# A change to a kernel

A Trainium2 kernel in raw Bass. Each change is traced through the code before it is run; then its result is given, and at the end why.

## The inputs

From the reference program:

~~~python
kernel_name = 'mk_adj_ffn_d1_adj_256_64fb1c'
~~~

The reference program's inputs, by name, type and shape:

~~~text
x: float32 [8, 2048, 256]
adj: int32 [8, 2048, 2048]
L0_gnn_W: float32 [512, 256]
L0_gnn_b: float32 [256]
L0_ffn_W_fx: float32 [512, 256]
L0_ffn_b_fx: float32 [512]
L0_ffn_W_x: float32 [512, 256]
L0_ffn_b_x: float32 [512]
L0_ffn_W_slice: float32 [64, 64]
L0_ffn_b_slice: float32 [64]
L0_ffn_temperature: float32 [1, 8, 1, 1]
L0_ffn_hy_in_w: float32 [1168, 512]
L0_ffn_hy_conv_w: float32 [640, 3]
L0_ffn_hy_conv_b: float32 [640]
L0_ffn_hy_dt_bias: float32 [8]
L0_ffn_hy_A_log: float32 [8]
L0_ffn_hy_D: float32 [8]
L0_ffn_hy_fcD_w: float32 [8, 512]
L0_ffn_hy_norm_w: float32 [512]
L0_ffn_hy_out_w: float32 [512, 512]
L0_ffn_out_w: float32 [256, 512]
L0_ffn_out_b: float32 [256]
~~~

## The kernel

This version passes the check below. Parts that the changes do not touch are left out, as marked.

~~~python
from contextlib import ExitStack
import concourse.bass as bass
from concourse import mybir
F32 = mybir.dt.float32
BF16 = mybir.dt.bfloat16
I32 = mybir.dt.int32
U32 = mybir.dt.uint32
ALU = mybir.AluOpType
ACT = mybir.ActivationFunctionType
AX_X = mybir.AxisListType.X
P = 128
B, N, C = 8, 2048, 256
# ... lines 13 to 17 left out
S = 25
TILES = N // P
PAIRS = TILES // 2
SEG = 8
NSEG = N // SEG
CAND = S + 1
TOP = 32
ROWS = N + 1
# ... lines 26 to 31 stand in the diff
            in_w_t, conv_w, conv_b, dt_bias, a_log, d_skip, fcd_t, norm_w, hyout_t, out_w_t, out_b, out):
    x_rows = x.rearrange("b n c -> (b n) c")
    out_rows = out.rearrange("b n c -> (b n) c")
    adj_rows = adj.rearrange("b n m -> (b n) m")
    tables = [nc.dram_tensor(f"normed_table{j}", (ROWS, C), F32, kind="Internal").ap() for j in range(2)]
    x2_rows = nc.dram_tensor("x2_rows", (B * N, C), F32, kind="Internal").ap()
    turned = nc.dram_tensor("turned_weights", (B * N, DI), F32, kind="Internal").ap()
    with ExitStack() as ctx:
        def sb(name, shape, dt=F32):
            return ctx.enter_context(nc.sbuf_tensor("sb_" + name, shape, dt))
        def sem(name):
            return ctx.enter_context(nc.semaphore(name))
# ... lines 44 to 47 left out
        eps_col = sb("eps_col", [P, 1])
        zeros = sb("zeros", [1, C])
# ... lines 50 to 57 left out
        wg = sb("gnn_w", [P, 4, C])
        wg_b = sb("gnn_b", [1, C])
# ... lines 60 to 77 left out
        w_out = sb("w_out", [P, 4, C])
        bout = sb("bout", [1, C])
        adj_t = sb("adj_t", [P, N], I32)
# ... lines 81 to 90 left out
        gathered = sb("gathered", [P, 2, S * C])
        agg = sb("agg", [P, C])
        agg_f = sb("agg_f", [P, C])
        x_t = sb("x_t", [P, 2, C])
        xn_t = sb("xn_t", [P, 2, C])
        h_t = sb("h_t", [P, 4, P])
        x2 = sb("x2", [P, 2, C])
        x2_back = sb("x2_back", [P, 2, C])
# ... lines 99 to 101 left out
        xn2 = sb("xn2", [P, 2, C])
# ... lines 103 to 112 left out
        out_t = sb("out_t", [P, 2, C])
        ln_x = sb("ln_x", [P, 2, C])
        ln_out = sb("ln_out", [P, 2, C])
# ... lines 116 to 140 left out
        y1 = u
        ss = sb("ss", [G, 1])
        rs = sb("rs", [G, 2])
        yg_t = u_t
        z_e, z_r, prod, bc_t, yg, ysq = (t[:, :] for t in (z_e, z_r, prod, bc_t, z_e, z_r))
# ... lines 146 to 151 stand in the diff
        swt_stored = [sem(f"swt_stored{s}") for s in range(2)]
        swcur_landed = [sem(f"swcur_landed{s}") for s in range(2)]
        x_landed = [sem(f"x_landed{s}") for s in range(2)]
        xn_landed = [sem(f"xn_landed{s}") for s in range(2)]
        lnx_landed = [sem(f"lnx_landed{s}") for s in range(2)]
        table_stored = [sem(f"table_stored{s}") for s in range(2)]
        zero_rows_stored = sem("zero_rows_stored")
        rows_gathered = [sem(f"rows_gathered{s}") for s in range(2)]
# ... lines 160 to 165 stand in the diff
        setup_psum = sem("setup_psum")
        setup_done = sem("setup_done")
        a_log_capped = sem("a_log_capped")
        neg_a_ready = sem("neg_a_ready")
        adj_used = sem("adj_used")
# ... lines 171 to 174 left out
        ln1_var_ready = sem("ln1_var_ready")
        ln1_rstd_ready = sem("ln1_rstd_ready")
        normed_ready = sem("normed_ready")
# ... lines 178 to 183 left out
        ln2_rstd_ready = sem("ln2_rstd_ready")
        x2_ready = sem("x2_ready")
        xn2_ready = sem("xn2_ready")
        xn2t_psum = sem("xn2t_psum")
        xn2t_ready = sem("xn2t_ready")
        logits_psum = sem("logits_psum")
        max_ready = sem("max_ready")
        masked = sem("masked")
        mask_step = sem("mask_step")
        bits_psum = sem("bits_psum")
        keys_ready = sem("keys_ready")
        norm_psum = sem("norm_psum")
        norm_used = sem("norm_used")
        exp_ready = sem("exp_ready")
        sw_ready = sem("sw_ready")
        swt_psum = sem("swt_psum")
        swt_kept = sem("swt_kept")
        swcur_free = sem("swcur_free")
        final_psum = sem("final_psum")
        out_ready = sem("out_ready")
# ... lines 204 to 208 left out
        ut_ready = sem("ut_ready")
        v_psum = sem("v_psum")
        zdt_psum = sem("zdt_psum")
        z_used = sem("z_used")
        scanned = sem("scanned")
        xs_copied = sem("xs_copied")
        mix3_psum = sem("mix3_psum")
        mix_half = sem("mix_half")
        sums_opened = sem("sums_opened")
        v3_ready = sem("v3_ready")
        softplus_parts = sem("softplus_parts")
        log_decay_ready = sem("log_decay_ready")
        decay_ready = sem("decay_ready")
        conv_psum = sem("conv_psum")
        conv_exp = sem("conv_exp")
        xbc_ready = sem("xbc_ready")
        spread_psum = sem("spread_psum")
# ... lines 226 to 241 left out
        def exists(m):
            return not isinstance(m, int) or 0 <= m < TOTAL
        def pairs(eng, b, start, pair, *flags):
            if start < PAIRS - 3:
                with eng.Fori(start, PAIRS - 2) as i:
# ... lines 247 to 249 left out
            pair(b, PAIRS - 2, 2, *flags)
            pair(b, PAIRS - 1, 0, *flags)
        def over_batches(eng, pair):
            pair(0, 0, 1, False, False)
            pairs(eng, 0, 1, pair, False, False)
            for i in range(MIX_PAIRS):
                pair(1, i, 1, False, True)
            pairs(eng, 1, MIX_PAIRS, pair, True, False)
            with eng.Fori(2, B - 1) as b:
                for i in range(MIX_PAIRS):
                    pair(b, i, 1, True, True)
                pairs(eng, b, MIX_PAIRS, pair, True, False)
            for i in range(PAIRS):
                pair(B - 1, i, 0, True, i < MIX_PAIRS)
        def over_batches_by_table(eng, pair):
            pair(0, 0, 1, False, 0)
            pairs(eng, 0, 1, pair, False, 0)
            with eng.Fori(0, MIX_PAIRS) as i:
                pair(1, i, 1, False, 1)
            pairs(eng, 1, MIX_PAIRS, pair, True, 1)
            with eng.Fori(0, (B - 4) // 2) as j:
                for own in range(2):
                    pairs(eng, 2 * j + 2 + own, 0, pair, True, own)
            pairs(eng, B - 2, 0, pair, True, 0)
            with eng.Fori(0, PAIRS - 3) as i:
# ... lines 275 to 303 stand in the diff
            sp.dma_start(rtemp[:, :], temperature.partition_broadcast(P)).then_inc(slices_landed, 16)
            for j in range(2):
                sp.dma_start(b_slice2[0:1, j * G:(j + 1) * G], b_slice).then_inc(slices_landed, 16)
            sp.dma_start(bx_col[:, :], b_x).then_inc(slices_landed, 16)
            chunks = "(m p) c -> p m c"
            for dst, src in (
# ... lines 310 to 323 left out
                (fcd[:, :, :], fcd_t.rearrange(chunks, p=P)),
                (normw[:, :], norm_w),
                (w_hyout[:, 0:2, :], hyout_t[0:2 * P].rearrange(chunks, p=P)),
                (w_hyout[:, 2:4, :], hyout_t[2 * P:].rearrange(chunks, p=P)),
                (w_out[:, :, :], out_w_t.rearrange(chunks, p=P)),
# ... lines 329 to 337 stand in the diff
                sp.dma_start(sw_cur[:, s, :], turned[bass.ds(m * P, P), :]).then_inc(swcur_landed[s], 16)
                sp.wait_ge(out_ready, m + 1)
                sp.wait_ge(x2_stored[s], 16 * loads + 16)
                sp.dma_start(x2_back[:, s, :], x2_rows[bass.ds(m * P, P), :]).then_inc(x2_landed[s], 16)
            def store_finished(m, s):
                sp.wait_ge(out_ready, m + 3)
                sp.dma_start(out_rows[bass.ds(m * P, P), :], out_t[:, s, :]).then_inc(out_stored[s], 16)
            def pair(b, i, prepare, finish, own):
                p = b * PAIRS + i
                for s in range(2):
                    n = 2 * p + s
                    sp.wait_ge(xn_free, n + 1)
                    sp.wait_ge(table_stored[s], 16 * (p + 2))
                    sp.dma_start(xn_t[:, s, :], tables[own][bass.ds((2 * i + s) * P, P), :]).then_inc(xn_landed[s], 16)
                    if exists(n + 1):
                        sp.wait_ge(x_free, n + 1)
                        sp.dma_start(x_t[:, 1 - s, :], x_rows[bass.ds((n + 1) * P, P), :]
                                     ).then_inc(x_landed[1 - s], 16)
                    for slot, q in to_normalise(p, s, prepare):
# ... lines 357 to 364 stand in the diff
                        sp.dma_start(tables[1 - own][bass.ds(row, P), :], ln_out[:, slot, :]
# ... lines 366 to 380 stand in the diff
            with sp.Fori(first // 2, TOTAL // 2 - 1) as q:
                for s in range(2):
                    load_to_finish(2 * q + 2 + s, s, q + 2)
                    store_finished(2 * q + s, s)
            for s in range(2):
                store_finished(TOTAL - 2 + s, s)
            for s in range(2):
                sp.wait_ge(out_stored[s], 16 * (TOTAL // 2 + 1))
                sp.wait_ge(table_stored[s], 16 * (TOTAL // 2 + 1))
                sp.wait_ge(swt_stored[s], 16 * (TOTAL // 2 + 1))
                sp.wait_ge(x2_stored[s], 16 * (TOTAL // 2 + 1))
            sp.wait_ge(zero_rows_stored, 32)
        @block.gpsimd
        def _(pool):
            steps = [0]
            def stepped(ins):
                steps[0] += 1
                ins.then_inc(const_step, 1)
            def wait_steps():
                pool.wait_ge(const_step, steps[0])
# ... lines 401 to 406 left out
            stepped(pool.memset(eps_col[:, :], LN_EPS))
# ... lines 408 to 430 left out
            diagonal(head_sel[32:64, :, G:P], 0, [[-1, H], [0, G]])
            diagonal(head_of_row[32:64, :], 0, [[-1, H]])
            wait_steps()
            for h in range(H):
                stepped(pool.tensor_tensor(delta[:, h, :], ident[:, 0:G], ident[:, G:P], ALU.add))
# ... lines 436 to 441 stand in the diff
                    n = 2 * p + s
                    pool.wait_ge(table_stored[0], 16 * (PAIRS * (b + 1) + 1))
                    pool.wait_ge(table_stored[1], 16 * (PAIRS * (b + 1) + 1))
                    pool.wait_ge(gather_free, n + 1)
                    pool.wait_ge(indices_ready, n + 1)
                    pool.sem_inc(gathers_begun, 1)
                    for k in range(S):
                        pool.indirect_dma_start(
                            out=gathered[:, s, k * C:(k + 1) * C], out_offset=None, in_=tables[own],
                            in_offset=bass.IndirectOffsetOnAxis(ap=indices[:, s, k:k + 1], axis=0),
# ... lines 452 to 454 left out
        def _(v):
            def ln1_stats(s, loads):
                v.wait_ge(lnx_landed[s], 16 * loads)
                v.bn_stats(stats1[:, s, :], ln_x[:, s, :])
                v.drain()
                v.bn_aggr(mv1[:, s, :], stats1[:, s, :]).then_inc(ln1_var_ready, 1)
            def make_keys(m):
                v.wait_ge(bits_psum, m + 1)
                v.scalar_tensor_tensor(out=keys[:, :], in0=bank[7][:, C:2 * C], scalar=0.0, in1=seg_base[:, :],
                                       op0=ALU.is_gt, op1=ALU.mult)
                v.drain()
                v.tensor_tensor(keys[:, :], keys[:, :], bank[7][:, C:2 * C], ALU.add).then_inc(keys_ready, 1)
            def top32(*jobs):
                for r in range(TOP // 8):
                    v.drain()
                    for best, values in jobs:
                        v.max(best[:, 8 * r:8 * r + 8], values)
                    if r < TOP // 8 - 1:
                        v.drain()
# ... lines 474 to 477 left out
            def unpack_segments():
                v.drain()
                v.tensor_copy(top_int[:, :], top_keys[:, :])
                v.drain()
# ... lines 482 to 484 left out
                v.drain()
                v.tensor_tensor(cand[:, :, :], top_base[:, 0:CAND].unsqueeze(2).to_broadcast([P, CAND, SEG]),
                                bit_index[:, :].unsqueeze(1).to_broadcast([P, CAND, SEG]), ALU.subtract)
                v.drain()
                v.scalar_tensor_tensor(out=cand[:, :, :].rearrange("p s e -> p (s e)"),
                                       in0=cand_bit[:, :, :].rearrange("p s e -> p (s e)"), scalar=0.0,
                                       in1=cand[:, :, :].rearrange("p s e -> p (s e)"),
                                       op0=ALU.is_gt, op1=ALU.mult)
            def table_indices(s):
                v.tensor_scalar(indices[:, s, 0:S], first[:, 0:S], -1.0, float(N), ALU.mult, ALU.add
                                ).then_inc(indices_ready, 1)
            def maximum_floor(s):
                v.tensor_scalar(floor[:, s:s + 1], first[:, S:S + 1], 0.0, -BIG, ALU.is_gt, ALU.mult)
# ... lines 498 to 503 left out
            v.drain()
            v.sem_inc(dve_consts, 1)
            v.sem_inc(gather_free, 2)
            v.sem_inc(x_free, 1)
            v.sem_inc(swt_kept, 2)
            v.sem_inc(out_ready, 2)
# ... lines 510 to 518 stand in the diff
                top32(by_segment)
                unpack_segments()
                if m < 3:
                    top32(by_column)
                if m < 2:
# ... lines 524 to 533 stand in the diff
            v.reciprocal(rtemp[:, :], rtemp[:, :])
            v.drain()
            for k in range(2):
                v.wait_ge(setup_psum, k + 1)
                v.tensor_tensor(wlog[:, k, :].rearrange("p (h g) -> p h g", h=H),
                                bank[3 + k][:, :].rearrange("p (h g) -> p h g", h=H),
                                rtemp[:, :].unsqueeze(2).to_broadcast([P, H, G]), ALU.mult)
            v.wait_ge(setup_psum, 3)
            v.tensor_tensor(blog[:, :].rearrange("p (h g) -> p h g", h=H),
                            bank[5][0:1, :].rearrange("p (h g) -> p h g", h=H),
                            rtemp[0:1, :].unsqueeze(2).to_broadcast([1, H, G]), ALU.mult)
            v.wait_ge(weights_landed, 16 * N_WEIGHTS)
            v.tensor_scalar(neg_a[:, :], neg_a[:, :], 88.0, None, ALU.min).then_inc(a_log_capped, 1)
            for k in range(4):
                v.tensor_scalar(w_hyout[:, k, :], w_hyout[:, k, :], normw[:, k:k + 1], None, ALU.mult)
            v.wait_ge(neg_a_ready, 1)
            v.tensor_scalar(neg_a[:, :], neg_a[:, :], -1.0, None, ALU.mult)
            v.drain()
            v.sem_inc(setup_done, 1)
            def finish_tile(m, s, q):
                v.wait_ge(x2_landed[s], 16 * (q + 1))
                v.wait_ge(out_stored[s], 16 * (q + 1))
                v.wait_ge(final_psum, m + 1)
                v.tensor_tensor(out_t[:, s, :], x2_back[:, s, :], bank[7][:, 0:C], ALU.add).then_inc(out_ready, 1)
            def head_maxima(m):
                v.wait_ge(logits_psum, m + 1)
                v.tensor_reduce(head_max[:, :], bank[5][:, :].rearrange("p (h g) -> p h g", h=H), AX_X, ALU.max)
                v.drain()
                v.tensor_scalar(head_neg[:, :], head_max[:, :], -1.0, None, ALU.mult).then_inc(max_ready, 1)
            def slice_weights(m):
                v.wait_ge(exp_ready, m + 1)
                v.reciprocal(head_rec[:, :], head_sum[:, :])
                v.drain()
                v.tensor_tensor(sw[:, :].rearrange("p (h g) -> p h g", h=H),
                                expo[:, :].rearrange("p (h g) -> p h g", h=H),
                                head_rec[:, :].unsqueeze(2).to_broadcast([P, H, G]), ALU.mult
# ... lines 570 to 573 left out
            def pair(b, i, prepare, finish, mixing):
                p = b * PAIRS + i
                for s in range(2):
                    n = 2 * p + s
                    v.wait_ge(rows_gathered[s], 16 * S * (p + 1))
                    if exists(n + 2):
                        table_indices(s)
                    v.tensor_reduce(agg[:, :], gathered[:, s, :].rearrange("p (k c) -> p c k", k=S), AX_X, ALU.max
                                    ).then_inc(gather_free, 1)
                    v.drain()
                    v.tensor_scalar(agg_f[:, :], agg[:, :], floor[:, s:s + 1], None, ALU.max).then_inc(agg_ready, 1)
                    if mixing:
                        mix_steps(b, i, s, 0)
                    if exists(n - 1):
                        head_maxima(n - 1)
                    for slot, q in to_normalise(p, s, prepare):
                        ln1_stats(slot, q + 1)
                    if exists(n + 4):
                        make_keys(n + 4)
                    if exists(n + 2):
                        maximum_floor(s)
                    if exists(n + 4):
                        top32(by_segment, by_column)
                    elif exists(n + 3):
                        top32(by_column)
                    if mixing:
                        mix_steps(b, i, s, 1)
                    if exists(n - 1):
                        slice_weights(n - 1)
                    v.wait_ge(x_landed[s], 16 * (p + 1))
                    v.wait_ge(x2_stored[s], 16 * (p + 1))
                    v.wait_ge(gnn_psum, n + 1)
                    v.scalar_tensor_tensor(out=x2[:, s, :], in0=bank[4][:, 0:C], scalar=0.0, in1=x_t[:, s, :],
                                           op0=ALU.max, op1=ALU.add).then_inc(x2_ready, 1)
                    v.drain()
                    v.bn_stats(stats2[:, :], x2[:, s, :]).then_inc(x_free, 1)
                    v.drain()
# ... lines 611 to 622 stand in the diff
                v.drain()
                v.memset(norm_sum[:, :], 0.0)
                v.wait_ge(sums_psum, done)
                v.tensor_copy(tok_sum[:, 1, :], bank[1][:, :]).then_inc(sums_copied, 1)
            def slice_tokens(done):
# ... lines 628 to 630 left out
                v.tensor_tensor(u[:, :].rearrange(by_head, h=H), bfx[:, :].rearrange(by_head, h=H),
                                bank[6][0:G, 0:H].unsqueeze(2).to_broadcast([G, H, HP]), ALU.mult)
                v.drain()
                v.reciprocal(rden[:, :], den[:, :])
                v.tensor_tensor(u[:, :], u[:, :], bank[2][0:G, :], ALU.add)
                v.drain()
                v.tensor_tensor(u[:, :].rearrange(by_head, h=H), u[:, :].rearrange(by_head, h=H),
                                rden[:, :].unsqueeze(2).to_broadcast([G, H, HP]), ALU.mult).then_inc(u_ready, 1)
            def conv_taps(done):
                v.wait_ge(v_psum, done)
                taps = conv_bc[:, :].rearrange("p (c k) -> p k c", k=K3)
                for k in range(K3):
                    v.tensor_tensor(v3[:, k, 0:DI], bank[2][0:G, :], taps[:, k, 0:DI], ALU.mult)
                    last = v.tensor_tensor(v3[:, k, DI:CONV], bank[6][0:G, 0:2 * NS], taps[:, k, DI:CONV], ALU.mult)
                last.then_inc(v3_ready, 1)
            def decays(done):
# ... lines 647 to 650 left out
                v.drain()
                v.tensor_copy(dt_blocks[0:32, 0:G], dt_v[0:32, :])
                v.tensor_copy(dt_blocks[32:64, G:P], dt_v[32:64, :])
                v.tensor_scalar(log_decay[:, :], dt_v[:, :], neg_a[:, 0:1], None, ALU.mult)
                v.reciprocal(z_r, z_r)
                v.drain()
                v.memset(log_decay[:, 0:1], -1e30).then_inc(log_decay_ready, 1)
                v.tensor_tensor(z_r, z_r, bank[2][0:G, :], ALU.mult).then_inc(z_used, 1)
            def conv_silu(done):
                v.wait_ge(conv_exp, done)
                v.tensor_scalar(xbc[:, :], xbc[:, :], 1.0, None, ALU.add)
                v.drain()
                v.reciprocal(xbc[:, :], xbc[:, :])
                v.drain()
                v.tensor_tensor(xbc[:, 0:DI], xbc[:, 0:DI], bank[2][:, :], ALU.mult)
                v.tensor_tensor(xbc[:, DI:CONV], xbc[:, DI:CONV], bank[6][:, 0:2 * NS], ALU.mult
                                ).then_inc(xbc_ready, 1)
            def scan_decays(done):
                v.wait_ge(spread_psum, done)
                v.tensor_tensor_scan(prod, bank[2][:, :], delta[:, :, :].rearrange("p h t -> p (h t)"),
                                     0.0, ALU.mult, ALU.add).then_inc(scanned, 1)
            def mixing_weights(done):
# ... lines 673 to 677 left out
                v.drain()
                v.tensor_tensor(prod3, prod3, gram[:, :].unsqueeze(1).to_broadcast([P, H, G]), ALU.mult)
                v.drain()
                v.tensor_tensor(w_mix[0:G, :, 1:G], prod3[0:G, :, 0:G - 1],
                                dt_col[0:G].unsqueeze(2).to_broadcast([G, H, G - 1]), ALU.mult)
                v.tensor_tensor(w_mix[G:P, :, 0:G - 1], prod3[G:P, :, G - 2::-1],
                                dt_col[G:P].unsqueeze(2).to_broadcast([G, H, G - 1]), ALU.mult
                                ).then_inc(wmix_ready, 1)
            def gate(done):
                v.wait_ge(y_psum, done)
                v.tensor_tensor(y1[:, :].rearrange("p (h c) -> p h c", h=H),
                                xbc[0:G, 0:DI].rearrange("p (h c) -> p h c", h=H),
                                bank[6][0:G, 400:400 + H].unsqueeze(2).to_broadcast([G, H, HP]), ALU.mult)
                v.drain()
                v.tensor_tensor(y1[:, :], y1[:, :], bank[2][0:G, :], ALU.add)
                v.drain()
                v.tensor_tensor(yg, y1[:, :], z_r, ALU.mult)
                v.drain()
                v.tensor_tensor_reduce(out=ysq, in0=yg, in1=yg, scale=1.0, scalar=0.0,
                                       op0=ALU.mult, op1=ALU.add, accum_out=ss[:, :]).then_inc(ss_ready, 1)
            def divide_by_root(done):
                v.wait_ge(rs_ready, done)
                v.tensor_scalar(yg, yg, rs[:, 1:2], None, ALU.mult).then_inc(yg_ready, 1)
# ... lines 701 to 705 left out
            def keep_mix(done):
                v.wait_ge(mix_psum, done)
                v.tensor_copy(mix[:, 2, :], bank[6][:, 0:C])
                v.wait_ge(mix3_psum, done)
                v.tensor_copy(mix[:, 3, :], bank[2][:, 0:C]).then_inc(mix_ready, 1)
            steps = {(1, 0): (copy_sums,), (1, 2): (slice_tokens,), (2, 2): (conv_taps,), (4, 0): (decays,),
                     (5, 0): (conv_silu,), (5, 2): (scan_decays,), (6, 1): (mixing_weights,), (7, 0): (gate,),
                     (7, 1): (divide_by_root,), (8, 1): (pair_outputs,), (9, 2): (keep_mix,)}
            def mix_steps(b, i, s, point):
                for step in steps.get((2 * i + s, point), ()):
                    step(b)
            over_batches(v, pair)
# ... lines 718 to 729 stand in the diff
        @block.scalar
        def _(act):
            def normalise(dst, src, mv, part, ready):
                nc.scalar.activation(part[:, 0:1], mv[:, 1:2], ACT.Ln, bias=eps_col[:, 0:1])
                nc.scalar.activation(part[:, 2:3], mv[:, 0:1], ACT.Copy, scale=-1.0)
                act.drain()
                nc.scalar.activation(part[:, 1:2], part[:, 0:1], ACT.Exp, scale=-0.5)
                act.drain()
                nc.scalar.activation(part[:, 3:4], part[:, 2:3], ACT.Identity, scale=part[:, 1:2])
                act.drain()
                nc.scalar.activation(dst, src, ACT.Identity, scale=part[:, 1:2], bias=part[:, 3:4]
                                     ).then_inc(ready, 1)
            def normalise1(m, s, q):
                act.wait_ge(table_stored[s], 16 * (q + 1))
                act.wait_ge(ln1_var_ready, m + 1)
                normalise(ln_out[:, s, :], ln_x[:, s, :], mv1[:, s, :], rstd1, normed_ready)
            def make_mask(m):
                act.wait_ge(adj_landed, 16 * (m + 1))
                if not isinstance(m, int) or m > 0:
                    act.wait_ge(bits_psum, m)
                nc.scalar.activation(mask[:, :], adj_t[:, :], ACT.Sign).then_inc(adj_used, 1)
                act.drain()
                nc.scalar.activation(mask[:, :], mask[:, :], ACT.Square).then_inc(masked, 1)
            def exponentials(m):
                act.wait_ge(max_ready, m + 1)
                for h in range(H):
                    cols = slice(h * G, (h + 1) * G)
                    last = nc.scalar.activation(expo[:, cols], bank[5][:, cols], ACT.Exp, bias=head_neg[:, h:h + 1],
                                                accum_out=head_sum[:, h:h + 1])
                last.then_inc(exp_ready, 1)
            def keep_turned(m, s, q):
                act.wait_ge(swt_stored[s], 16 * (q + 1))
                act.wait_ge(swt_psum, m + 1)
                nc.scalar.activation(swt_out[:, s, :], bank[3][:, :], ACT.Copy).then_inc(swt_kept, 1)
                act.wait_ge(swt_kept, m + 3)
# ... lines 765 to 775 stand in the diff
            def pair(b, i, prepare, finish, mixing):
                p = b * PAIRS + i
                for s in range(2):
                    n = 2 * p + s
                    if mixing:
                        mix_steps(b, i, s, 0)
                    if exists(n - 1):
                        exponentials(n - 1)
                    for slot, q in to_normalise(p, s, prepare):
                        normalise1(2 * q + slot, slot, q)
# ... lines 786 to 788 left out
                    if exists(n + 5):
                        make_mask(n + 5)
                    if mixing:
                        mix_steps(b, i, s, 1)
                    if exists(n - 1):
# ... lines 794 to 797 left out
                    nc.scalar.activation(xn2_t[:, :, :], bank[4][:, C:2 * C].rearrange("p (m c) -> p m c", m=2),
                                         ACT.Copy).then_inc(xn2t_ready, 1)
                    if mixing and (2 * i + s, 2) in steps:
                        act.wait_ge(norm_used, n + 1)
                        mix_steps(b, i, s, 2)
# ... lines 803 to 809 left out
            def softplus(done):
                act.wait_ge(zdt_psum, done)
                nc.scalar.activation(dt_y[0:32, :], bank[6][0:32, P:P + G], ACT.Identity, bias=dt_b[0:32, 0:1])
                nc.scalar.activation(dt_y[32:64, :], bank[6][32:64, P:P + G][:, ::-1], ACT.Identity,
                                     bias=dt_b[32:64, 0:1])
                act.drain()
                nc.scalar.activation(dt_a[:, :], dt_y[:, :], ACT.Abs)
                nc.scalar.activation(z_e, bank[2][0:G, :], ACT.Exp, scale=-1.0)
                act.drain()
                nc.scalar.activation(dt_a[:, :], dt_a[:, :], ACT.Exp, scale=-1.0)
                act.drain()
                nc.scalar.activation(dt_l[:, :], dt_a[:, :], ACT.Ln, bias=ones_col[0:G, 0:1]
                                     ).then_inc(softplus_parts, 1)
            def exp_decays(done):
                act.wait_ge(log_decay_ready, done)
                nc.scalar.activation(decay[:, :], log_decay[:, :], ACT.Exp).then_inc(decay_ready, 1)
            def conv_exps(done):
                act.wait_ge(conv_psum, done)
                nc.scalar.activation(xbc[:, 0:DI], bank[2][:, :], ACT.Exp, scale=-1.0)
                nc.scalar.activation(xbc[:, DI:CONV], bank[6][:, 0:2 * NS], ACT.Exp, scale=-1.0
# ... lines 830 to 837 left out
            def root_mean_square(done):
                act.wait_ge(ss_ready, done)
                nc.scalar.activation(rs[:, 0:1], ss[:, :], ACT.Ln, scale=1.0 / DI, bias=eps_col[0:G, 0:1])
                act.drain()
                nc.scalar.activation(rs[:, 1:2], rs[:, 0:1], ACT.Exp, scale=-0.5).then_inc(rs_ready, 1)
# ... lines 843 to 850 left out
            steps = {(1, 0): (copy_sums,), (2, 0): (copy_u,), (3, 2): (softplus,), (4, 2): (exp_decays, conv_exps),
                     (5, 2): (copy_bc,), (6, 1): (copy_xs,), (7, 0): (root_mean_square,), (7, 2): (copy_yg,),
                     (9, 2): (keep_mix,)}
            def mix_steps(b, i, s, point):
                for step in steps.get((2 * i + s, point), ()):
                    step(b)
            over_batches(act, pair)
            exponentials(TOTAL - 1)
            keep_turned(TOTAL - 1, 1, TOTAL // 2 - 1)
            act.wait_ge(norm_used, TOTAL + 1)
            for at in sorted(steps):
                if keep_mix in steps[at]:
                    act.wait_ge(swcur_free, TOTAL - TILES + 2)
                for step in steps[at]:
                    step(B)
        @block.tensor
        def _(pe):
# ... lines 868 to 874 left out
            def finish_tile(m, s, loads, mixes):
                pe.wait_ge(mix_ready, mixes)
                pe.wait_ge(swcur_landed[s], 16 * loads)
                for k in range(4):
                    last = mm(bank[7][:, 0:C], sw_cur[:, s, k * P:(k + 1) * P], mix[:, k, :],
                              start=(k == 0), stop=False)
                last.then_inc(swcur_free, 1)
                mm(bank[7][:, 0:C], ones[:, :], bout[:, :], start=False, stop=True).then_inc(final_psum, 1)
            def pack_bits(m):
                pe.wait_ge(masked, m + 1)
                if not isinstance(m, int) or m > 0:
                    pe.wait_ge(keys_ready, m)
                columns = mask[:, :].rearrange("p (g e) -> p e g", e=SEG)
                for e in range(SEG):
                    last = mm(bank[7][:, C:2 * C], pack[:, e, :], columns[:, e, :], start=(e == 0), stop=(e == SEG - 1))
                last.then_inc(bits_psum, 1)
            def add_slices(m, s):
# ... lines 892 to 897 left out
                    last = mm(bank[6][:, 508 + k:509 + k], sw[:, k * P:(k + 1) * P], ones_col[:, :],
                              start=True, stop=True)
                last.then_inc(norm_psum, 1)
                for k in range(2):
                    mm(bank[k][:, :], xn2[:, s, k * P:(k + 1) * P], sw[:, :], start=False, stop=False,
# ... lines 903 to 908 stand in the diff
                    last = mm(bank[3 + k][:, m * P:(m + 1) * P], w_x_raw[:, m, k * P:(k + 1) * P], slice_pair[:, :],
                              start=True, stop=True)
                last.then_inc(setup_psum, 1)
            for m in range(4):
# ... lines 913 to 919 stand in the diff
            pe.sem_inc(swcur_free, 2)
            pe.sem_inc(xn_free, 2)
            pe.wait_ge(setup_done, 1)
            pe.wait_ge(weights_landed, 16 * N_WEIGHTS)
            def pair(b, i, prepare, finish, mixing):
                p = b * PAIRS + i
                for s in range(2):
# ... lines 927 to 933 left out
                    if mixing and (2 * i + s, 0) in steps:
                        pe.wait_ge(norm_used, n)
                        mix_steps(b, i, s, 0)
                    pe.wait_ge(agg_ready, n + 1)
                    for k in range(2):
                        last = nc.tensor.transpose(bank[3][:, (2 + k) * P:(3 + k) * P], agg_f[:, k * P:(k + 1) * P],
                                                   ident[:, :])
                    last.then_inc(h_psum, 1)
                    pe.wait_ge(h_ready, n + 1)
# ... lines 943 to 956 stand in the diff
                        add_slices(n - 1, 1 - s)
                    pe.wait_ge(xn2_ready, n + 1)
                    for k in range(2):
                        last = nc.tensor.transpose(bank[4][:, C + k * P:C + (k + 1) * P],
                                                   xn2[:, s, k * P:(k + 1) * P], ident[:, :])
                    last.then_inc(xn2t_psum, 1)
                    pe.wait_ge(xn2t_ready, n + 1)
                    for k in range(2):
                        mm(bank[5][:, :], xn2_t[:, k, :], wlog[:, k, :], start=(k == 0), stop=False)
                    mm(bank[5][:, :], ones[:, :], blog[:, :], start=False, stop=True).then_inc(logits_psum, 1)
# ... lines 967 to 972 stand in the diff
                              stop=True, skip_group_check=True)
                last.then_inc(sums_psum, 1)
            def slice_tokens(done):
                pe.wait_ge(sums_copied, 2 * done)
                open_sums()
                for h in range(H):
                    cols = slice(h * HP, (h + 1) * HP)
# ... lines 980 to 1048 left out
            def make_mix(done):
                pe.wait_ge(ot_ready, done)
                for m in range(3):
                    dst = bank[2][:, m * C:(m + 1) * C] if m < 2 else bank[6][:, 0:C]
                    last = mm(dst, ot_pair[:, m, :], w_out[:, m, :], start=True, stop=True)
                last.then_inc(mix_psum, 1)
            def end_mix(done):
                pe.wait_ge(mix_half, done)
                mm(bank[2][:, 0:C], ot_pair[:, 3, :], w_out[:, 3, :], start=True, stop=True).then_inc(mix3_psum, 1)
            steps = {(0, 2): (close_sums,), (1, 1): (slice_tokens,), (2, 0): (turn_tokens,), (2, 1): (project_xbc,),
                     (3, 0): (project_gate,), (4, 1): (convolve,), (5, 1): (spread,), (6, 0): (correlate,),
                     (6, 2): (outputs,), (7, 1): (turn_outputs,), (8, 0): (project_out,), (9, 0): (make_mix,),
                     (9, 2): (end_mix,)}
            def mix_steps(b, i, s, point):
                for step in steps.get((2 * i + s, point), ()):
                    step(b)
# ... lines 1065 to 1077 stand in the diff
                    finish_tile(2 * q + s, s, q + 1, B)
def kernel(x, adj, L0_gnn_W, L0_gnn_b, L0_ffn_W_fx, L0_ffn_b_fx, L0_ffn_W_x, L0_ffn_b_x, L0_ffn_W_slice,
           L0_ffn_b_slice, L0_ffn_temperature, L0_ffn_hy_in_w, L0_ffn_hy_conv_w, L0_ffn_hy_conv_b,
           L0_ffn_hy_dt_bias, L0_ffn_hy_A_log, L0_ffn_hy_D, L0_ffn_hy_fcD_w, L0_ffn_hy_norm_w,
           L0_ffn_hy_out_w, L0_ffn_out_w, L0_ffn_out_b):
# ... lines 1083 to 1103 left out
    args["out"] = nc.dram_tensor("out_x", (B, N, C), F32, kind="ExternalOutput").ap()
# ... lines 1105 to 1107 left out
~~~

## The check

Each version is built for the chip and then run in the instruction-level simulator with its race detector on. The run must end, and the outputs must be finite and agree with the reference within bounds. A version can fail by a data race, a semaphore race, a deadlock, NaN or inf, wrong values, a read of memory that it has not written, or a refusal by the build. The simulator fills memory that was never written with NaN and refuses most reads of bytes that still belong to an earlier tile.

## Change 1, to the kernel above

~~~diff
--- before.py
+++ after.py
@@ -26,6 +26,8 @@
 LN_EPS = 1e-5
 BIG = 3.0e38
 TOTAL = B * TILES
+CHUNK = 4
+CATCH_UP = TOTAL - TILES // 3 - 1
 MIX_PAIRS = 5
 LAG = TILES + 2 * MIX_PAIRS
 def adj_ffn(nc, x, adj, gnn_w, gnn_b, wfx_t, b_fx, w_x, b_x, wslice_t, b_slice, temperature,
@@ -146,6 +148,12 @@
         ot_pair = sb("ot_pair", [P, 4, P])
         mix = sb("mix", [P, 4, C])
         w_x_raw = mix[:, :, :]
+        first_x = gathered[:, 0, 0:TILES * C].rearrange("p (m c) -> p m c", m=TILES)
+        first_stats = gathered[:, 1, 0:TILES * 6].rearrange("p (m c) -> p m c", m=TILES)
+        first_mv = gathered[:, 1, TILES * 6:TILES * 8].rearrange("p (m c) -> p m c", m=TILES)
+        first_rstd = gathered[:, 1, TILES * 8:TILES * 9]
+        first_x_landed = sem("first_x_landed")
+        first_table_stored = sem("first_table_stored")
         adj_landed = sem("adj_landed")
         x2_stored = [sem(f"x2_stored{s}") for s in range(2)]
         x2_landed = [sem(f"x2_landed{s}") for s in range(2)]
@@ -160,6 +168,9 @@
         out_stored = [sem(f"out_stored{s}") for s in range(2)]
         weights_landed = sem("weights_landed")
         slices_landed = sem("slices_landed")
+        first_var_ready = sem("first_var_ready")
+        first_rstd_ready = sem("first_rstd_ready")
+        first_normed = sem("first_normed")
         consts_ready = sem("consts_ready")
         const_step = sem("const_step")
         dve_consts = sem("dve_consts")
@@ -275,29 +286,36 @@
                 pair(B - 1, i, 0, True, 1)
             for i in range(PAIRS - 3, PAIRS):
                 pair(B - 1, i, 0, True, 1)
+        def to_finish(n, p, s):
+            if isinstance(n, int) and n >= CATCH_UP:
+                start = CATCH_UP - LAG + 3 * (n - CATCH_UP)
+                return [(m, m % 2, m // 2) for m in range(start, min(start + 3, TOTAL - TILES))]
+            return [(n - LAG, s, p - LAG // 2)]
         def to_normalise(p, s, prepare):
             if prepare == 2:
                 return [(slot, p + PAIRS + s) for slot in range(2)]
             return [(s, p + PAIRS)] if prepare else []
         @block.sync
         def _(sp):
-            for s in range(2):
-                sp.dma_start(ln_x[:, s, :], x_rows[s * P:(s + 1) * P, :]).then_inc(lnx_landed[s], 16)
+            for k in range(TILES // CHUNK):
+                rows = slice(k * CHUNK * P, (k + 1) * CHUNK * P)
+                sp.dma_start(first_x[:, k * CHUNK:(k + 1) * CHUNK, :], x_rows[rows, :].rearrange("(m p) c -> p m c", p=P)
+                             ).then_inc(first_x_landed, 16)
             sp.dma_start(adj_t[:, :], adj_rows[0:P, :]).then_inc(adj_landed, 16)
-            with sp.Fori(0, PAIRS - 1) as i:
-                for s in range(2):
-                    m = 2 * i + s
-                    sp.wait_ge(normed_ready, m + 1)
-                    sp.dma_start(tables[0][bass.ds(m * P, P), :], ln_out[:, s, :]).then_inc(table_stored[s], 16)
-                    sp.dma_start(ln_x[:, s, :], x_rows[bass.ds((m + 2) * P, P), :]).then_inc(lnx_landed[s], 16)
-            for s in range(2):
-                m = TILES - 2 + s
-                sp.wait_ge(normed_ready, m + 1)
-                sp.dma_start(tables[0][m * P:(m + 1) * P, :], ln_out[:, s, :]).then_inc(table_stored[s], 16)
-            sp.dma_start(x_t[:, 0, :], x_rows[0:P, :]).then_inc(x_landed[0], 16)
             sp.wait_ge(dve_consts, 1)
             for j in range(2):
                 sp.dma_start(tables[j][N:ROWS, :], zeros[:, :]).then_inc(zero_rows_stored, 16)
+            sp.dma_start(x_t[:, 0, :], x_rows[0:P, :]).then_inc(x_landed[0], 16)
+            def load_adjacency(m):
+                sp.wait_ge(adj_used, m)
+                sp.dma_start(adj_t[:, :], adj_rows[m * P:(m + 1) * P, :]).then_inc(adj_landed, 16)
+            load_adjacency(1)
+            for k in range(TILES // CHUNK):
+                rows = slice(k * CHUNK * P, (k + 1) * CHUNK * P)
+                sp.wait_ge(first_normed, k + 1)
+                sp.dma_start(tables[0][rows, :].rearrange("(m p) c -> p m c", p=P), first_x[:, k * CHUNK:(k + 1) * CHUNK, :]
+                             ).then_inc(first_table_stored, 16)
+            load_adjacency(2)
             sp.dma_start(slice_pair[0:G, 0:G], wslice_t).then_inc(slices_landed, 16)
             sp.dma_start(slice_pair[G:P, G:P], wslice_t).then_inc(slices_landed, 16)
             sp.dma_start(w_x_raw, w_x.rearrange("(m p) c -> p m c", p=P)).then_inc(slices_landed, 16)
@@ -329,9 +347,9 @@
                 (bout[:, :], out_b),
             ):
                 sp.dma_start(dst, src).then_inc(weights_landed, 16)
-            for m in range(1, 6):
-                sp.wait_ge(adj_used, m)
-                sp.dma_start(adj_t[:, :], adj_rows[m * P:(m + 1) * P, :]).then_inc(adj_landed, 16)
+            for m in range(3, 6):
+                load_adjacency(m)
+            sp.wait_ge(first_table_stored, 16 * TILES // CHUNK)
             def load_to_finish(m, s, loads):
                 sp.wait_ge(swcur_free, m + 1)
                 sp.wait_ge(swt_stored[s], 16 * loads + 16)
@@ -357,8 +375,9 @@
                         sp.wait_ge(normed_ready, 2 * q + slot - 1)
                         sp.dma_start(ln_x[:, slot, :], x_rows[bass.ds((2 * q + slot) * P, P), :]
                                      ).then_inc(lnx_landed[slot], 16)
-                    if finish:
-                        load_to_finish(n - LAG, s, p - LAG // 2 + 1)
+                    ending = to_finish(n, p, s) if finish else []
+                    for m, slot, q in ending[:2]:
+                        load_to_finish(m, slot, q + 1)
                     for slot, q in to_normalise(p, s, prepare):
                         row = (2 * i + s if prepare == 1 else 2 * (i + s) + slot) * P
                         sp.wait_ge(normed_ready, 2 * q + slot + 1)
@@ -366,15 +385,16 @@
                                      ).then_inc(table_stored[slot], 16)
                     sp.wait_ge(x2_ready, n + 1)
                     sp.dma_start(x2_rows[bass.ds(n * P, P), :], x2[:, s, :]).then_inc(x2_stored[s], 16)
-                    if finish:
-                        store_finished(n - LAG, s)
+                    for m, slot, q in ending[:1]:
+                        store_finished(m, slot)
                     if exists(n + 6):
                         sp.wait_ge(adj_used, n + 6)
                         sp.dma_start(adj_t[:, :], adj_rows[bass.ds((n + 6) * P, P), :]).then_inc(adj_landed, 16)
+                    for m, slot, q in ending[2:]:
+                        load_to_finish(m, slot, q + 1)
+                    for m, slot, q in ending[1:]:
+                        store_finished(m, slot)
             over_batches_by_table(sp, pair)
-            for m in range(TOTAL - LAG, TOTAL - TILES):
-                load_to_finish(m, m % 2, m // 2 + 1)
-                store_finished(m, m % 2)
             first = TOTAL - TILES
             for s in range(2):
                 load_to_finish(first + s, s, first // 2 + 1)
@@ -436,6 +456,7 @@
             wait_steps()
             pool.sem_inc(consts_ready, 1)
             pool.wait_ge(zero_rows_stored, 32)
+            pool.wait_ge(first_table_stored, 16 * TILES // CHUNK)
             def pair(b, i, prepare, finish, own):
                 p = b * PAIRS + i
                 for s in range(2):
@@ -510,9 +531,27 @@
             v.sem_inc(norm_used, 1)
             for s in range(2):
                 v.sem_inc(table_stored[s], 16)
+                v.sem_inc(table_stored[s], 16 * PAIRS)
+                v.sem_inc(lnx_landed[s], 16 * PAIRS)
                 v.sem_inc(swt_stored[s], 16)
                 v.sem_inc(x2_stored[s], 16)
                 v.sem_inc(out_stored[s], 16)
+            v.sem_inc(ln1_var_ready, TILES)
+            v.sem_inc(normed_ready, TILES)
+            for m in range(TILES):
+                if m % CHUNK == 0:
+                    v.wait_ge(first_x_landed, 16 * (m // CHUNK + 1))
+                v.bn_stats(first_stats[:, m, :], first_x[:, m, :])
+            v.drain()
+            for m in range(TILES):
+                last = v.bn_aggr(first_mv[:, m, :], first_stats[:, m, :])
+            last.then_inc(first_var_ready, 1)
+            v.wait_ge(first_rstd_ready, 1)
+            for m in range(TILES):
+                last = v.tensor_scalar(first_x[:, m, :], first_x[:, m, :], first_mv[:, m, 0:1], first_rstd[:, m:m + 1],
+                                       ALU.subtract, ALU.mult)
+                if m % CHUNK == CHUNK - 1:
+                    last.then_inc(first_normed, 1)
             v.wait_ge(consts_ready, 1)
             for m in range(4):
                 make_keys(m)
@@ -524,10 +563,6 @@
                     v.drain()
                     table_indices(m)
                     maximum_floor(m)
-                if m == 0:
-                    with v.Fori(0, PAIRS) as i:
-                        for s in range(2):
-                            ln1_stats(s, i + 1)
             v.wait_ge(slices_landed, 16 * N_SLICE_LOADS)
             v.tensor_scalar(rtemp[:, :], rtemp[:, :], 1e-6, None, ALU.max)
             v.drain()
@@ -611,12 +646,15 @@
                     v.bn_aggr(mv2[:, :], stats2[:, :]).then_inc(ln2_var_ready, 1)
                     if exists(n + 4):
                         unpack_segments()
-                    if finish and exists(n - LAG):
-                        finish_tile(n - LAG, s, p - LAG // 2)
+                    ending = to_finish(n, p, s) if finish else []
+                    for m, slot, q in ending[:1]:
+                        finish_tile(m, slot, q)
                     if exists(n - 1):
                         add_norm(n - 1)
                     if mixing:
                         mix_steps(b, i, s, 2)
+                    for m, slot, q in ending[1:]:
+                        finish_tile(m, slot, q)
             def copy_sums(done):
                 v.drain()
                 v.tensor_copy(snorm[:, :], norm_sum[:, :])
@@ -718,12 +756,9 @@
             head_maxima(TOTAL - 1)
             slice_weights(TOTAL - 1)
             add_norm(TOTAL - 1)
-            for i in range(MIX_PAIRS):
-                for s in range(2):
-                    mix_steps(B, i, s, 0)
-                    mix_steps(B, i, s, 1)
-                    finish_tile(TOTAL - LAG + 2 * i + s, s, (TOTAL - LAG) // 2 + i)
-                    mix_steps(B, i, s, 2)
+            for at in sorted(steps):
+                for step in steps[at]:
+                    step(B)
             with v.Fori((TOTAL - TILES) // 2, TOTAL // 2) as q:
                 for s in range(2):
                     finish_tile(2 * q + s, s, q)
@@ -765,11 +800,11 @@
                 act.dma_start(turned[bass.ds(m * P, P), :], swt_out[:, s, :]).then_inc(swt_stored[s], 16)
             act.preload_act_table_set("natural_log_exp_and_others")
             act.wait_ge(consts_ready, 1)
-            make_mask(0)
-            with act.Fori(0, PAIRS) as i:
-                for s in range(2):
-                    normalise1(2 * i + s, s, i)
-            for m in range(1, 5):
+            act.wait_ge(first_var_ready, 1)
+            nc.scalar.activation(first_rstd, first_mv[:, :, 1], ACT.Ln, bias=eps_col[:, 0:1])
+            act.drain()
+            nc.scalar.activation(first_rstd, first_rstd, ACT.Exp, scale=-0.5).then_inc(first_rstd_ready, 1)
+            for m in range(5):
                 make_mask(m)
             act.wait_ge(a_log_capped, 1)
             nc.scalar.activation(neg_a[:, :], neg_a[:, :], ACT.Exp).then_inc(neg_a_ready, 1)
@@ -903,6 +938,7 @@
                        skip_group_check=True)
             pe.wait_ge(consts_ready, 1)
             pack_bits(0)
+            pack_bits(1)
             pe.wait_ge(slices_landed, 16 * N_SLICE_LOADS)
             for k in range(2):
                 for m in range(4):
@@ -913,7 +949,7 @@
                 mm(bank[5][0:1, m * P:(m + 1) * P], bx_col[:, m:m + 1], slice_pair[:, :], start=True, stop=False)
                 last = mm(bank[5][0:1, m * P:(m + 1) * P], ones[0:1, 0:1], b_slice2[:, :], start=False, stop=True)
             last.then_inc(setup_psum, 1)
-            for m in range(1, 5):
+            for m in range(2, 5):
                 pack_bits(m)
             pe.wait_ge(dve_consts, 1)
             open_sums()
@@ -943,14 +979,15 @@
                     for k in range(4):
                         mm(bank[4][:, 0:C], h_t[:, k, :], wg[:, k, :], start=(k == 0), stop=False)
                     mm(bank[4][:, 0:C], ones[:, :], wg_b[:, :], start=False, stop=True).then_inc(gnn_psum, 1)
+                    ending = to_finish(n, p, s) if finish else []
                     if finish:
-                        pe.wait_ge(out_ready, n - LAG + 2)
+                        pe.wait_ge(out_ready, ending[0][0] + 2)
                     if exists(n + 5):
                         pack_bits(n + 5)
                     else:
                         pe.wait_ge(keys_ready, TOTAL)
-                    if finish:
-                        finish_tile(n - LAG, s, p - LAG // 2 + 1, b - 1 if mixing else b)
+                    for m, slot, q in ending[:1]:
+                        finish_tile(m, slot, q + 1, b - 1 if mixing else b)
                     if mixing:
                         mix_steps(b, i, s, 1)
                     if exists(n - 1):
@@ -967,6 +1004,9 @@
                     if mixing and (2 * i + s, 2) in steps:
                         pe.wait_ge(norm_used, n + 1)
                         mix_steps(b, i, s, 2)
+                    for m, slot, q in ending[1:]:
+                        pe.wait_ge(out_ready, m + 2)
+                        finish_tile(m, slot, q + 1, b)
             def close_sums(done):
                 for k in range(2):
                     last = mm(bank[k][:, :], zeros[0:1, 0:P], zeros[0:1, 0:1].to_broadcast([1, DI]), start=False,
@@ -1065,13 +1105,9 @@
             over_batches(pe, pair)
             add_slices(TOTAL - 1, 1)
             pe.wait_ge(norm_used, TOTAL + 1)
-            for i in range(MIX_PAIRS):
-                for s in range(2):
-                    mix_steps(B, i, s, 0)
-                    mix_steps(B, i, s, 1)
-                    pe.wait_ge(out_ready, TOTAL - LAG + 2 * i + s + 2)
-                    finish_tile(TOTAL - LAG + 2 * i + s, s, (TOTAL - LAG) // 2 + i + 1, B - 1)
-                    mix_steps(B, i, s, 2)
+            for at in sorted(steps):
+                for step in steps[at]:
+                    step(B)
             with pe.Fori((TOTAL - TILES) // 2, TOTAL // 2) as q:
                 for s in range(2):
                     pe.wait_ge(out_ready, 2 * q + s + 2)
~~~

### Trace

1. Hunks in order.
   - Constants: CHUNK=4, CATCH_UP=128-5-1=122.
   - Views `first_x`, `first_stats`, `first_mv`, `first_rstd` on `gathered`; semaphores `first_x_landed`, `first_table_stored`, `first_var_ready`, `first_rstd_ready`, `first_normed`.
   - `to_finish` returns up to three (m, slot, q).
   - SP start: four chunk loads on one semaphore, adjacency loads interleaved, four chunk stores, later a wait for 64.
   - SP pair: loads and stores follow `ending`; tail loop removed.
   - Pool: a wait on `first_table_stored`.
   - DVE start: credits on `table_stored`, `lnx_landed`, `ln1_var_ready`, `normed_ready`; batched layernorm; old `ln1_stats` loop gone.
   - DVE pair and tail: `ending`, then plain mix steps.
   - ACT start: batched Ln/Exp before the five masks.
   - PE: `pack_bits(1)` moved up; `ending`; tail without finish tiles (bank 7).

2. Sizes. `first_x` needs 16*256=4096 of the 6400 columns of slot 0. In slot 1, stats take 0:96, mv 96:128, rstd 128:144. `gathered` does not grow. The views are disjoint and in bounds.

3. Who fills `first_x` before the first read? SP issues k=0..3 back to back, each `.then_inc(first_x_landed, 16)`, with nothing between them. DVE reads with `if m % CHUNK == 0: v.wait_ge(first_x_landed, 16 * (m // CHUNK + 1))`. At m=0 the threshold is 16; at m=4, 32; at m=8, 48; at m=12, 64. Possible increments total 64 from four DMAs, all in flight. Does 16 prove that chunk 0 landed? Each DMA posts its 16 increments piecewise as its engines finish. The Trainium skill's DMA page states that completion is not FIFO per issuing engine, and that with two DMAs in flight on one semaphore a wait for 16*(k+1) can pass on the later DMA's early completions. So 10 increments from chunk 0 and 6 from chunk 1 meet the wait at m=0, while some partitions of chunk 0 are not written. Only the wait for 64 at m=12 is a full count, and it comes after `bn_stats` of m=0..11. No other wait stands before these reads: `consts_ready` comes later, and `dve_consts` is DVE's own.

4. Might the kernel already rely on such partial counts? `weights_landed` is awaited as `16 * N_WEIGHTS`, `slices_landed` as `16 * N_SLICE_LOADS`, and `zero_rows_stored` as 32, all totals. `rows_gathered[s]` is awaited for all S gathers of a slot. Adjacency loads are separated by `adj_used`, and the removed `ln_x` loads used one semaphore per slot with `normed_ready` between reuses. The new `first_table_stored` is awaited as 16*16/4=64, also a total. Among the printed waits, `first_x_landed` is the one that takes intermediate thresholds with several DMAs outstanding. Step 3 stands.

5. Rest of the first layernorm. `v.drain()` separates stats from aggr. The last `bn_aggr` increments `first_var_ready`; ACT waits for 1 and for `consts_ready` (which covers `eps_col`), runs Ln, drains, runs Exp and increments `first_rstd_ready`; DVE waits before its scalar operands are read. The two [P,1] scalars are both fp32. The in-place subtract and multiply overlaps exactly. Each chunk's last instruction increments `first_normed`, and SP waits k+1. That chain is closed.

6. Can a gather overwrite `first_x` too early? `gather_free` is credited early, but Pool waits for `first_table_stored` 64, so the stores have finished reading. Slot 1 is covered too, since all normalising precedes the last `first_normed`. SP's first `xn_t` load also follows its own wait for 64.

7. Credits. `table_stored`: 16+128=144, which Pool wants at b=0, and ACT wants 16*9=144 for q=8. `lnx_landed`: 128+16=144 for q=8. `normed_ready`: 16, against 15 and 16 for loads and 17 for the first store. `ln1_var_ready`: 17 for m=16. Final: 144+56*16=1040=16*65. All agree.

8. Start-up cycle? `load_adjacency(1)` needs make_mask(0), which needs `first_var_ready`, which needs only loads already issued. `load_adjacency(2)` needs make_mask(1), hence bits_psum 1 from pack_bits(0). pack_bits(1) needs keys 1, which DVE makes after its layernorm. pack_bits(2) follows `slices_landed`, whose loads come after `load_adjacency(2)` without needing it. Loads 3, 4 and 5 need bits_psum 2, 3 and 4, each supplied. No cycle.

9. Catch-up. n=121 gives 95; n=122 gives 96,97,98; 123 gives 99..101; 126 gives 108..110; 127 gives 111. Every tile appears once. SP's integer iterations i=5..7 are exactly n=122..127. At n=122, load 98 waits for swcur_free 99 and out_ready 99, both from tile 96, whose slot it reuses. DVE's finish of 98 needs store 96, issued before that load. `mixes` is b=7, the mix of batch 6, as tiles 96..111 need.

10. Bank 7 in catch-up. PE writes tile 97 after out_ready 99; DVE's make_keys(126) precedes finish 96. make_keys(127) follows DVE's finish 98, and PE waits for keys_ready 128 before tile 99. No overlap there.

11. Tail: the removed `out_ready` waits held PE behind DVE steps. Printed chains remain (`sums_copied`, `ot_ready`, `mix_half`, `mix3_psum`). Lines 980 to 1048 are left out, so the waits of the middle PE steps cannot be read. ACT's `swcur_free` 114 equals 2+112 and is met by tile 111. DVE's keep_mix follows its own finish of 111.

12. Ranking. The first fault met is at DVE's first `bn_stats`: thresholds 16, 32 and 48 on `first_x_landed` can be met by increments of different DMAs. The ambiguity is in the program on every schedule. The unordered read of `first_x` is its consequence, so a data-race report is the alternative; a semaphore-race report is the forecast. Everything else printed closes.

Verdict before the run: it fails with a semaphore race (chance of passing: 17 in 100).

### Result

The version failed with a semaphore race.

~~~text
SemaphoreRace: DVE (I-5788) waits for semaphore $100 first_x_landed >= 16, which can be met by SP (I-52) (incremented it to 16) and also by SP (I-55) (incremented it to 64): on hardware the wait may pass after either.
~~~

## Trying a fix

Step 3 found this fault. The message's `first_x_landed` >= 16 is DVE's wait at m=0, which SP (I-52), the first chunk load, or SP (I-55), the fourth, can meet; 64 is the total of all four. Each chunk load needs its own counter, awaited for its full 16.

~~~diff
--- before.py
+++ after.py
@@ -153,5 +153,5 @@
         first_mv = gathered[:, 1, TILES * 6:TILES * 8].rearrange("p (m c) -> p m c", m=TILES)
         first_rstd = gathered[:, 1, TILES * 8:TILES * 9]
-        first_x_landed = sem("first_x_landed")
+        first_x_landed = [sem(f"first_x_landed{k}") for k in range(TILES // CHUNK)]
         first_table_stored = sem("first_table_stored")
         adj_landed = sem("adj_landed")
@@ -301,5 +301,5 @@
                 rows = slice(k * CHUNK * P, (k + 1) * CHUNK * P)
                 sp.dma_start(first_x[:, k * CHUNK:(k + 1) * CHUNK, :], x_rows[rows, :].rearrange("(m p) c -> p m c", p=P)
-                             ).then_inc(first_x_landed, 16)
+                             ).then_inc(first_x_landed[k], 16)
             sp.dma_start(adj_t[:, :], adj_rows[0:P, :]).then_inc(adj_landed, 16)
             sp.wait_ge(dve_consts, 1)
@@ -541,5 +541,5 @@
             for m in range(TILES):
                 if m % CHUNK == 0:
-                    v.wait_ge(first_x_landed, 16 * (m // CHUNK + 1))
+                    v.wait_ge(first_x_landed[m // CHUNK], 16)
                 v.bn_stats(first_stats[:, m, :], first_x[:, m, :])
             v.drain()
~~~

Each of the four semaphores receives one load's 16 increments, so a wait for 16 proves that this chunk has landed and no other load can meet it. Chunks 1 to 3 can still load while chunk 0 is being read. Three more semaphores are allocated; the printed declarations suggest room for them, but some are left out. The main risk is a second fault in the catch-up or the tail, whose middle PE steps are not printed. Chance of passing: 82 in 100.

The patched version passed the check.

The pass confirms that a semaphore per chunk closes the reported race, and that no second fault lay behind it in the simulator; the patched version was not run on a chip. The patch cures the fault and adds no order beyond it: chunks 1 to 3 may still be in flight while chunk 0 is read. It gives up only three more semaphores. No other printed wait needs the same mending.

## Why change 1 failed

The rule behind the message: a DMA's increment that a wait does not count must be ordered after the wait, or after the increments that the wait counts. The increments of the later chunk loads are ordered after neither. The Trainium skill's DMA page gives the mechanism: two DMAs in flight on one semaphore can fill each other's count. Before the change, `ln_x` had one semaphore per slot, and `normed_ready` stood between its reuses.

A chip would be exposed too: the page reports stale partitions from this pattern on trn2, though this kernel was not run there. Here `bn_stats` could take stale bytes into the layernorm statistics.

The trace in hindsight. The forecast was right, and step 3 decided it. One phrase of step 8 is wrong as worded: the slice loads do depend on `load_adjacency(2)`, because they stand behind its `adj_used` wait in the sync engine's program order. That wait is met through `pack_bits(0)`, ahead of the slice loads, so the finding of no cycle stands. The counts hold: credits of 144, the final 1040 = 16*65, CATCH_UP 122, tiles 96 to 111 over n=122 to 127, and swcur_free 114. Step 11 rests on left-out lines, and says so. The pass of the patched version settles, for the simulator, the doubts about the credits, the start-up order, the catch-up and the tail, since the patch leaves them alone.

To carry over. When a load is split into several DMAs that share one semaphore with no wait between them, check every wait below the full total: it proves nothing about which chunk has landed. Either wait for the full total, or give each chunk that is awaited while others are in flight its own semaphore.
